# A change to a kernel

A Trainium2 kernel in raw Bass. Each change is traced through the code before it is run; then its result is given, and at the end why.

## The inputs

From the reference program:

~~~python
kernel_name = 'mk_sandwich_d4_jaxref_r8_53e42c'
~~~

The reference program's inputs, by name, type and shape:

~~~text
L0_attn_x: float32 [2, 1024, 512]
L0_attn_Wq: float32 [512, 16, 32]
L0_attn_bq: float32 [16, 32]
L0_attn_Wk: float32 [512, 16, 1]
L0_attn_bk: float32 [16, 1]
L0_attn_Wv: float32 [512, 16, 1]
L0_attn_bv: float32 [16, 1]
L0_ffn_gate_w: float32 [1792, 512]
L0_ffn_gate_su: float32 [1792, 4]
L0_ffn_gate_sv: float32 [4, 512]
L0_ffn_up_w: float32 [1792, 512]
L0_ffn_up_su: float32 [1792, 4]
L0_ffn_up_sv: float32 [4, 512]
L0_ffn_down_w: float32 [512, 1792]
L0_ffn_down_su: float32 [512, 4]
L0_ffn_down_sv: float32 [4, 1792]
L1_attn_Wqkv: float32 [512, 544]
L1_attn_Wo: float32 [512, 512]
L1_ffn_sign: float32 [512, 512]
L1_ffn_scale: float32 []
L2_attn_in_proj_w: float32 [10304, 512]
L2_attn_conv_weight: float32 [6144, 4]
L2_attn_conv_bias: float32 [6144]
L2_attn_dt_bias: float32 [64]
L2_attn_A_log: float32 [64]
L2_attn_D: float32 [64]
L2_attn_norm_weight: float32 [4096]
L2_attn_out_proj_w: float32 [512, 4096]
L2_ffn_scaling0: float32 [512]
L2_ffn_scaling2: float32 [512]
L2_ffn_scaling4: float32 [512]
L2_ffn_bias: float32 [512]
L2_ffn_w1_bits: int32 [512, 512]
L2_ffn_w3_bits: int32 [512, 512]
L3_attn_Wqkv: float32 [512, 384]
L3_attn_bqkv: float32 [384]
L3_attn_Wo: float32 [128, 512]
L3_attn_bo: float32 [512]
L3_ffn_gate_qweight: int32 [64, 1376]
L3_ffn_gate_scales: float16 [4, 1376]
L3_ffn_gate_zeros: int32 [4, 172]
L3_ffn_up_qweight: int32 [64, 1376]
L3_ffn_up_scales: float16 [4, 1376]
L3_ffn_up_zeros: int32 [4, 172]
L3_ffn_down_qweight: int32 [172, 512]
L3_ffn_down_scales: float16 [11, 512]
L3_ffn_down_zeros: int32 [11, 64]
~~~

## The kernel

This version passes the check below. Parts that the changes do not touch are left out, as marked.

~~~python
from contextlib import ExitStack, contextmanager
import numpy as np
import concourse.bass as bass
from concourse import mybir
F32 = mybir.dt.float32
F16 = mybir.dt.float16
I32 = mybir.dt.int32
ALU = mybir.AluOpType
ACT = mybir.ActivationFunctionType
AXX = mybir.AxisListType.X
ds = bass.ds
P = 128
TOK = 2048
NT = TOK // P
NB = 2
TPB = NT // NB
# ... lines 17 to 19 left out
C = 512
KT = C // P
EPS = 1e-5
WS = 64.0
ACTS = 64.0
# ... lines 25 to 27 left out
class Tally:
    def __init__(self, base=0):
        self.base, self.off = base, 0
    def add(self, n=1):
# ... lines 32 to 34 left out
class Chain(Tally):
# ... lines 36 to 44 left out
    def link(self, ins, alone=None):
        self.wait(self.mark(ins))
        if alone:
            alone(self.eng)
@contextmanager
def loop(eng, n, *tallies):
    outside = [(t.base, t.off) for t, _ in tallies]
    with eng.Fori(0, n) as i:
        for (t, per), (base, off) in zip(tallies, outside):
            t.base, t.off = i * per + base + off if per else base + off, 0
        yield i
        for t, per in tallies:
            assert t.off == per, (t.off, per)
    for (t, per), (base, off) in zip(tallies, outside):
        t.base, t.off = base, off + n * per
def build(nc, A, start=0, stop=8):
    yb = 1 if start == 0 else 0
    ctx = ExitStack()
    with ctx:
# ... lines 64 to 68 left out
        xt_hi = sb("xt_hi", [P, KT, TOK], F16)
        xt_lo = sb("xt_lo", [P, KT, TOK], F16)
        ident = sb("ident", [P, P], F32)
        tmp = sb("tmp", [P, 2, C], F32)
        xn = sb("xn", [P, 2, C], F32)
# ... lines 74 to 90 left out
        psum = ctx.enter_context(nc.psum_tensor("psum", [P, 8, 512], F32))
        ps_g = psum[:, 0:4, :]
        ps_y = psum[:, 4:6, :]
        ps_t = psum[:, 6, :].rearrange("p (k c) -> p k c", k=4)
        ps_m = psum[:, 7, :]
# ... lines 96 to 98 left out
        y_sd = sem("y_sd")
        y_rs = sem("y_rs")
        y_norm = sem("y_norm")
        x_new = sem("x_new")
        x_mv = sem("x_mv")
        x_sd = sem("x_sd")
        x_rs = sem("x_rs")
        x_norm = sem("x_norm")
        x_tr = sem("x_tr")
        xt_h = sem("xt_h")
        xt_ok = sem("xt_ok")
# ... lines 110 to 115 left out
        class Tail:
# ... lines 117 to 134 left out
            def act_y_norm(act, r, j, y):
                q = j % 2
                act.wait_ge(y_rs, r + 1)
                nc.scalar.activation(tmp[:, q, :], y, ACT.Identity, bias=rs[:, 0, q, 1:2],
                                     scale=rs[:, 0, q, 0:1]).then_inc(y_norm, 1)
# ... lines 140 to 163 left out
            def act_x_norm(act, n, t, j):
                q = j % 2
                act.wait_ge(x_rs, n + 1)
                nc.scalar.activation(xn[:, q, :], x[:, t, :], ACT.Identity, bias=rs[:, 1, q, 1:2],
                                     scale=rs[:, 1, q, 0:1]).then_inc(x_norm, 1)
# ... lines 169 to 177 left out
            def pe_x(pe, n, j, first=False):
                pe.wait_ge(x_norm, n + 1)
                if not first:
                    pe.wait_ge(xt_ok, n)
                for k in range(KT):
                    last = nc.tensor.transpose(ps_t[:, k, :], xn[:, j % 2, k * P:(k + 1) * P], ident[:, :])
                last.then_inc(x_tr, 1)
            @staticmethod
            def act_hi(act, n, t):
                act.wait_ge(x_tr, n + 1)
                nc.scalar.activation(xt_hi[:, :, ds(t * P, P)], ps_t[:, :, :], ACT.Copy).then_inc(xt_h, 1)
            @staticmethod
            def dve_lo(dve, n, t):
                dve.wait_ge(xt_h, n + 1)
                nc.vector.tensor_tensor(xt_lo[:, :, ds(t * P, P)], ps_t[:, :, :], xt_hi[:, :, ds(t * P, P)],
                                        ALU.subtract).then_inc(xt_ok, 1)
        def y_psum(j):
            return ps_y[:, j % 2, :]
        def dve_group(dve, ch, s, g, y=y_psum, last_layer=False, before=None, tiles=GT):
# ... lines 197 to 330 left out
        def pe_ffn(pe, s, F, gh, gl, uh, ul, dh, dl, hh, hl, w_ok, n_w, base, done=None, last_layer=False, n_down=None):
            pe.wait_ge(w_ok, n_w)
            def group(g):
                pe.wait_ge(xt_ok, g * GT + (NT * s + GT))
# ... lines 335 to 351 left out
                def y_tile(j):
                    r = g * GT + (NT * (s - yb) + j)
                    if j >= 2:
                        pe.wait_ge(y_norm, r - 1)
                    tok = slice(j * P, (j + 1) * P)
                    for f in range(F):
                        if j == 0:
                            pe.wait_ge(hid_lo, g * F + (base + f + 1))
# ... lines 360 to 370 left out
        def act_ffn(act, s, F, hh, base, eps, sg, hd, y=y_psum, last_layer=False, before=None, beside=None):
            def group(g):
                for f in range(F):
# ... lines 374 to 378 left out
                    nc.scalar.activation(sg[:, f % 2, :], ps_g[:, b, :], ACT.Silu, scale=1.0 / WS).then_inc(silu_ok, 1)
                    if f:
                        act.wait_ge(hid_ok, i)
                        nc.scalar.activation(hh[:, f - 1, :], hd[:, (f - 1) % 2, :], ACT.Copy).then_inc(hid_hi, 1)
                    if beside and isinstance(g, int):
                        beside(f)
                act.wait_ge(hid_ok, g * F + (base + F))
                nc.scalar.activation(hh[:, F - 1, :], hd[:, (F - 1) % 2, :], ACT.Copy).then_inc(hid_hi, 1)
# ... lines 387 to 394 left out
            else:
                with act.Fori(0, NG) as g:
                    group(g)
        def dve_ffn(dve, ch, s, F, hh, hl, base, sg, hd, y=y_psum, last_layer=False, beside=None):
            def group(g):
                for f in range(F):
                    i = g * F + (base + f)
# ... lines 402 to 406 left out
                    nc.vector.scalar_tensor_tensor(out=hd[:, f % 2, :], in0=ps_g[:, b + 1, :], scalar=ACTS / WS,
                                                   in1=sg[:, f % 2, :], op0=ALU.mult, op1=ALU.mult).then_inc(hid_ok, 1)
                    if f:
                        dve.wait_ge(hid_hi, i)
                        nc.vector.tensor_tensor(hl[:, f - 1, :], hd[:, (f - 1) % 2, :], hh[:, f - 1, :],
                                                ALU.subtract).then_inc(hid_lo, 1)
                    if beside and isinstance(g, int):
                        beside(f)
                dve.wait_ge(hid_hi, g * F + (base + F))
                nc.vector.tensor_tensor(hl[:, F - 1, :], hd[:, (F - 1) % 2, :], hh[:, F - 1, :],
                                        ALU.subtract).then_inc(hid_lo, 1)
# ... lines 418 to 422 left out
            if beside:
                group(0)
                with loop(dve, NG - 1, (ch, links)) as i:
                    group(i + 1)
            else:
                with loop(dve, NG, (ch, links)) as g:
                    group(g)
        H2, D2 = 32, 16
        QR = 4 * D2
        a2_qs = carve(0, [H2, TPB * P], F16)
# ... lines 433 to 435 left out
        a2_oh = carve(90624, [KT, C], F16)
# ... lines 437 to 439 left out
        a2_ks = carve(107008, [TPB * P], F16)
        a2_kh = carve(109056, [TPB * P], F16)
        a2_kl = carve(111104, [TPB * P], F16)
        VW = 32
        a2_v = carve(127776, [TPB, VW], F32)
        a2_mx = carve(128800, [2, 2, H2], F32)
        a2_z = carve(129312, [P], F16)
        a2_p2 = carve(119072, [4, 4 * P], F32)
        a2_ps = [a2_p[:, 0:4], a2_p[:, 4:8], a2_p2]
        a2_ac = carve(129568, [2, 4 * P], F32)
        a2_ar = carve(113696, [H2, D2], F32)
        a2_ah = carve(115744, [KT, P], F16)
        a2_al = carve(116768, [KT, P], F16)
        a2_mt = carve(117920, [P], F16)
        a2_rd = carve(118176, [H2], F32)
# ... lines 455 to 473 left out
        a2_md = sem("a2_md")
        a2_mc = sem("a2_mc")
        a2_mt_p = sem("a2_mt_p")
        a2_mt_a = sem("a2_mt_a")
        a2_mrow = sem("a2_mrow")
        a2_s = sem("a2_s")
        a2_e = sem("a2_e")
        a2_pv = sem("a2_pv")
        a2_ev = sem("a2_ev")
        a2_at = sem("a2_at")
        a2_o = sem("a2_o")
        a2_tr = sem("a2_tr")
        a2_thi = sem("a2_thi")
        a2_tlo = sem("a2_tlo")
        QS2 = 4 * 5
        QP2 = 4 * 3
        QDMA = 2 * QS2 + 4
        def max_units(t):
            n = (t + 1) * P
            units = []
            for first, w in ((0, min(n, 512)), (512, n - 512)):
# ... lines 495 to 541 stand in the diff
        s3_h = carve(8192, [KT, C], F16)
        s3_l = carve(12288, [KT, C], F16)
        s3_s = carve(16384, [8], F32)
        s3_in = sem("s3_in")
        s3_scale = sem("s3_scale")
        s3_w = sem("s3_w")
        s3_sp = sem("s3_sp")
        s3_eps = sem("s3_eps")
        HS, PS, GS, KC = 64, 64, 8, 4
        HG = HS // GS
        GF = HG * PS
        IW = 2 * GF + 2 * P
        FT = IW // P
        CT = FT - GF // P
        SW = IW // 2
        m4_acc = carve(0, [NT, C], F32)
        m4_wh = carve(32768, [KT, IW + C], F16)
        m4_wl = carve(47104, [KT, IW + C], F16)
# ... lines 560 to 589 left out
        m4_e0 = xn.rearrange("p a (h t) -> p (a h) t", t=P)
# ... lines 591 to 735 left out
        def arena_free(eng, layer):
            if layer > start:
                if layer == 1:
                    eng.wait_ge(xt_ok, 2 * NT)
                else:
                    eng.wait_ge(y_ready, NT * (layer - start - yb))
# ... lines 742 to 747 left out
        def sp_l0_attn(sp):
# ... lines 749 to 751 left out
            row = lambda n, w: A[n].rearrange("a b -> (a b)").rearrange("(o n) -> o n", o=1).broadcast_to([P, w])
            sp.dma_start(b0q.rearrange("p d h -> p (d h)"), row("L0_attn_bq", C)).then_inc(a0_in, 16)
            sp.dma_start(b0[:, D0:2 * D0], row("L0_attn_bk", D0)).then_inc(a0_in, 16)
            sp.dma_start(b0[:, 2 * D0:], row("L0_attn_bv", D0)).then_inc(a0_in, 16)
# ... lines 756 to 772 left out
        def sp_out(sp):
            xout = A["out"].rearrange("b (t p) c -> p (b t) c", p=P)
            for q in range(4):
                if stop > 1:
                    sp.wait_ge(x_new, (stop - start - yb - 1) * NT + (q + 1) * 4)
                else:
                    sp.wait_ge(xt_ok, 2 * NT)
# ... lines 780 to 787 left out
        def pool_l0_ffn(pool):
            for i, (m, k, cols, h_, l_) in enumerate(chunks):
                w = cols.stop - cols.start
                pool.wait_ge(w1_hi, i + 1)
                nc.gpsimd.tensor_tensor(l_, we1[:, i % 2, 0:w], h_, ALU.subtract).then_inc(w1_lo, 1)
# ... lines 793 to 796 left out
        def pe_l0_attn(pe):
            pe.wait_ge(a0_wh, 2)
            with pe.Fori(0, NG) as g:
                pe.wait_ge(xt_ok, g * GT + GT)
# ... lines 801 to 832 left out
        def act_l0_attn(act, ch):
            act.wait_ge(a0_w, 2)
            nc.scalar.activation(w0h, w0, ACT.Copy, scale=WS).then_inc(a0_wh, 1)
            with loop(act, NG, (ch, 0)) as g:
                act.wait_ge(a0_lg, g * 1 + 2)
                nc.scalar.activation(lg0, lg0, ACT.Exp).then_inc(a0_ex, 1)
# ... lines 839 to 845 left out
        def act_l0_ffn(act):
            for i, (m, k, cols, h_, l_) in enumerate(chunks):
                w = cols.stop - cols.start
                act.wait_ge(w1_eff, i + 1)
                nc.scalar.activation(h_, we1[:, i % 2, 0:w], ACT.Copy).then_inc(w1_hi, 1)
            act_ffn(act, 1 - start, F0, hid_h, 0, epsc[:, 1:2], sg1, hd1)
        def dve_x0(dve, ch):
# ... lines 853 to 858 left out
            Tail.dve_lo(dve, NT - 1, NT - 1)
        def dve_l0_attn(dve, ch):
            dve.wait_ge(a0_in, 96)
            nc.vector.tensor_reduce(w0[:, :, 0:D0], w0q, AXX, ALU.add).then_inc(a0_w, 1)
            nc.vector.tensor_reduce(b0[:, 0:D0], b0q, AXX, ALU.add).then_inc(a0_w, 1)
            dve.wait_ge(a0_wh, 1)
            nc.vector.scalar_tensor_tensor(out=w0l, in0=w0, scalar=WS, in1=w0h, op0=ALU.mult,
                                           op1=ALU.subtract).then_inc(a0_wh, 1)
            nc.vector.memset(sc0, 0.0).then_inc(a0_lg, 1)
            with loop(dve, NG, (ch, 16 + 2 * GT)) as g:
                dve.wait_ge(a0_qkv, g + 1)
                psq = ps_m[:, 0:GT * QKV0].rearrange("p (j w) -> p j w", j=GT)
                ch.link(nc.vector.scalar_tensor_tensor(out=qkv0, in0=psq, scalar=1.0 / WS,
                                                       in1=b0.unsqueeze(1).broadcast_to([P, GT, QKV0]),
                                                       op0=ALU.mult, op1=ALU.add))
                ch.link(nc.vector.tensor_tensor(lg0, qkv0[:, :, 0:D0].unsqueeze(3).broadcast_to([P, GT, D0, D0]),
                                                qkv0[:, :, D0:2 * D0].unsqueeze(2).broadcast_to([P, GT, D0, D0]), ALU.mult))
                ch.link(nc.vector.tensor_reduce(mx0, lg0, AXX, ALU.max))
                ch.link(nc.vector.tensor_tensor(lg0, lg0, mx0.unsqueeze(3).broadcast_to([P, GT, D0, D0]), ALU.subtract))
                nc.vector.tensor_scalar(lg0, lg0, float(D0) ** -0.5, None, ALU.mult).then_inc(a0_lg, 1)
                dve.wait_ge(a0_ex, g + 1)
                ch.link(nc.vector.tensor_reduce(sm0, lg0, AXX, ALU.add))
                ch.link(nc.vector.tensor_tensor(pv0, lg0, qkv0[:, :, 2 * D0:].unsqueeze(2).broadcast_to([P, GT, D0, D0]), ALU.mult))
                ch.link(nc.vector.tensor_reduce(o0, pv0, AXX, ALU.add))
                ch.link(nc.vector.reciprocal(sm0, sm0))
                ch.link(nc.vector.tensor_tensor(o0, o0, sm0, ALU.mult))
                ch.link(nc.vector.tensor_reduce(sc0[:, 0, :], o0, AXX, ALU.add))
                ch.link(nc.vector.tensor_scalar(sc0[:, 0, :], sc0[:, 0, :], 1.0 / D0, None, ALU.mult))
                ch.link(nc.vector.tensor_tensor(o0, o0, sc0[:, 0, :].unsqueeze(2).broadcast_to([P, GT, D0]), ALU.subtract))
                ch.link(nc.vector.tensor_tensor(sq0, o0, o0, ALU.mult))
                nc.vector.tensor_reduce(sc0[:, 3, :], sq0, AXX, ALU.add).then_inc(dve_seq, 1); ch.off += 1
                ch.wait(ch.base + ch.off)
                nc.vector.tensor_scalar(sc0[:, 1, :], sc0[:, 3, :], 1.0 / D0, None, ALU.mult).then_inc(a0_var, 1)
                dve.wait_ge(a0_sd, g + 1)
                ch.link(nc.vector.reciprocal(sc0[:, 3, :], sc0[:, 2, :]))
                ch.link(nc.vector.tensor_tensor(o0, o0, sc0[:, 3, :].unsqueeze(2).broadcast_to([P, GT, D0]), ALU.mult))
                for j in range(GT):
                    xv = x[:, g * GT + j, :].rearrange("p (d h) -> p d h", h=H0)
                    v = nc.vector.tensor_tensor(xv, xv, o0[:, j, :].unsqueeze(2).broadcast_to([P, D0, H0]), ALU.add)
                ch.off -= 0
                v.then_inc(x_sd0, 1)
                for j in range(GT):
# ... lines 901 to 904 left out
                    if j:
                        Tail.dve_lo(dve, g * GT + (NT + j - 1), g * GT + (j - 1))
                Tail.dve_lo(dve, g * GT + (NT + GT - 1), g * GT + (GT - 1))
# ... lines 908 to 917 left out
        def sp_l1_attn(sp):
# ... lines 919 to 927 left out
            for b in range(NB):
                sp.wait_ge(a2_klo, 2 * (b + 1))
                if b:
                    sp.wait_ge(y_ready, NT * (s - yb) + TPB * b)
                for rep, src in enumerate((a2_kh, a2_kl, a2_kh, a2_kl)):
                    sp.dma_start(a2_ks[rep * D2:(rep + 1) * D2], src[0:D2]).then_inc(a2_dma, 16)
# ... lines 934 to 936 left out
                for t in range(TPB):
                    sp.wait_ge(a2_mt_a, TPB * b + t + 1)
                    sp.dma_start(a2_qs[QR + 2:QR + 3, :, t * P:(t + 1) * P], a2_mt[0:H2]).then_inc(a2_mrow, 16)
        def q_rows(eng, gg, heads, done):
            for h in heads:
                for rep, src in enumerate((a2_qh, a2_qh, a2_ql, a2_ql)):
                    eng.dma_start(a2_qs[rep * D2:(rep + 1) * D2, h:H2:8, gg * GW:(gg + 1) * GW],
                                  src[h * D2:(h + 1) * D2]).then_inc(done, 16)
        def pool_l1_attn(pool):
            s = 2 - start
            for b in range(NB):
                if b:
                    pool.wait_ge(y_ready, NT * (s - yb) + TPB * b)
                for gg in range(2):
                    pool.wait_ge(a2_qlo, KT * (2 * b + gg + 1))
                    q_rows(pool, gg, range(5, 8), a2_dmp)
        def pe_l1_attn(pe):
            s = 2 - start
            pe.wait_ge(a2_wlo, 3)
            pe.wait_ge(a2_md, 2)
            pe.wait_ge(a2_in, 16 * 7)
            um, ue, uv = Tally(), Tally(), Tally()
# ... lines 959 to 966 stand in the diff
                    last = nc.tensor.matmul(psum[:, bank, a * w:(a + 1) * w], q, a2_ks[0:QR + 2, c:c + w], start=True,
                                            stop=not diag)
                    if diag:
                        last = nc.tensor.matmul(psum[:, bank, (a + 1) * w - P:(a + 1) * w], a2_id, a2_mqk, start=False,
                                                stop=True)
# ... lines 972 to 980 stand in the diff
                    last = nc.tensor.matmul(out, a2_id, a2_mkq.unsqueeze(1).broadcast_to([P, 4, P]), start=False, stop=True)
                last.then_inc(a2_s, 1)
                ue.add()
            def value_units(t, g):
# ... lines 985 to 996 stand in the diff
                    for k in range(KT):
                        cols = ds(b * (TPB * P) + gg * GW, GW)
                        last = three(pe, ps_y[0:D2, gg, :], a2_wh[:, k, C:C + D2], a2_wl[:, k, C:C + D2],
                                     xt_hi[:, k, cols], xt_lo[:, k, cols], k == 0, k == KT - 1)
                    last.then_inc(a2_kp, 1)
                for t in range(TPB):
                    tok = ds(b * (TPB * P) + t * P, P)
                    for k in range(KT):
                        last = three(pe, ps_m[:, t * D2:(t + 1) * D2], xt_hi[:, k, tok], xt_lo[:, k, tok],
                                     a2_wh[:, k, C + D2:], a2_wl[:, k, C + D2:], k == 0, k == KT - 1)
                last.then_inc(a2_vp, 1)
                for gg in range(2):
                    for f in range(KT):
                        if gg:
                            pe.wait_ge(a2_qlo, b * (2 * KT) + (f + 1))
                        for k in range(KT):
                            cols = ds(b * (TPB * P) + gg * GW, GW)
                            fc = slice(f * P, (f + 1) * P)
                            last = three(pe, ps_g[:, f, :], a2_wh[:, k, fc], a2_wl[:, k, fc], xt_hi[:, k, cols],
                                         xt_lo[:, k, cols], k == 0, k == KT - 1)
                        last.then_inc(a2_qp, 1)
                pe.wait_ge(a2_dma, b * (16 * QDMA) + 16 * QDMA)
# ... lines 1019 to 1025 stand in the diff
                        max_unit(t, *u)
                    elif what == "row":
                        if t > 3:
                            pe.wait_ge(a2_mc, b * 4 + (t - 3))
# ... lines 1030 to 1036 stand in the diff
                        alone(pe)
# ... lines 1038 to 1061 stand in the diff
                    elif what == "project":
                        pe.wait_ge(a2_tlo, i + 1)
                        for k in range(KT):
                            last = three(pe, ps_m, a2_ah[:, k, :], a2_al[:, k, :], a2_oh[:, k, :], a2_ol[:, k, :],
# ... lines 1066 to 1072 stand in the diff
            nc.scalar.activation(a2_wh, a2_raw, ACT.Copy, scale=WS).then_inc(a2_whi, 1)
            nc.scalar.activation(a2_oh, a2_rwo, ACT.Copy, scale=WS).then_inc(a2_whi, 1)
            act.sem_inc(a2_e, 2)
            ue = Tally()
            with loop(act, NB, (ue, 8 * sum(t + 1 for t in range(TPB)))) as b:
                for gg in range(2):
                    act.wait_ge(a2_kp, b * 2 + (gg + 1))
                    nc.scalar.activation(a2_kh[0:D2, gg * GW:(gg + 1) * GW], ps_y[0:D2, gg, :], ACT.Copy,
                                         scale=1.0 / WS).then_inc(a2_khi, 1)
                act.wait_ge(a2_vp, b + 1)
                nc.scalar.activation(a2_v[:, :, 0:D2], ps_m[:, 0:TPB * D2].rearrange("p (t d) -> p t d", t=TPB), ACT.Copy,
                                     scale=1.0 / WS).then_inc(a2_vok, 1)
                for gg in range(2):
                    if gg:
                        act.wait_ge(a2_dma, b * (16 * QDMA) + 16 * (4 + QS2))
                        act.wait_ge(a2_dmp, b * (32 * QP2) + 16 * QP2)
                    for f in range(KT):
                        act.wait_ge(a2_qp, b * (2 * KT) + (gg * KT + f + 1))
                        nc.scalar.activation(a2_qh[:, f, :], ps_g[:, f, :], ACT.Copy, scale=0.25 / WS).then_inc(a2_qhi, 1)
                for what, t, *u in steps2():
                    i = b * TPB + t
                    if what == "row":
                        act.wait_ge(a2_mt_p, i + 1)
                        if t:
                            act.wait_ge(a2_mrow, i * 16)
                        nc.scalar.activation(a2_mt[0:H2], ps_m[0:H2, 0:P], ACT.Copy, scale=-1.0).then_inc(a2_mt_a, 1)
                    elif what == "score":
                        act.wait_ge(a2_s, ue(1))
# ... lines 1101 to 1116 stand in the diff
                        Tail.act_y_norm(act, i + NT * (s - yb), t, ps_m)
                    elif what == "x_sd":
# ... lines 1119 to 1126 stand in the diff
            nc.vector.scalar_tensor_tensor(out=a2_wl, in0=a2_raw, scalar=WS, in1=a2_wh, op0=ALU.mult,
                                           op1=ALU.subtract).then_inc(a2_wlo, 1)
            nc.vector.scalar_tensor_tensor(out=a2_ol, in0=a2_rwo, scalar=WS, in1=a2_oh, op0=ALU.mult,
                                           op1=ALU.subtract).then_inc(a2_wlo, 1)
            nc.vector.memset(a2_v, 0.0).then_inc(a2_wlo, 1)
            dve.wait_ge(a2_wlo, 3)
# ... lines 1133 to 1139 stand in the diff
                    nc.vector.scalar_tensor_tensor(out=a2_kl[0:D2, w], in0=ps_y[0:D2, gg, :], scalar=1.0 / WS,
                                                   in1=a2_kh[0:D2, w], op0=ALU.mult, op1=ALU.subtract).then_inc(a2_klo, 1)
                for gg in range(2):
                    for f in range(KT):
                        dve.wait_ge(a2_qhi, b * (2 * KT) + (gg * KT + f + 1))
                        nc.vector.scalar_tensor_tensor(out=a2_ql[:, f, :], in0=ps_g[:, f, :], scalar=0.25 / WS,
                                                       in1=a2_qh[:, f, :], op0=ALU.mult,
                                                       op1=ALU.subtract).then_inc(a2_qlo, 1)
                for what, t, *u in steps2():
# ... lines 1149 to 1155 stand in the diff
                        dve.wait_ge(a2_ms, um(1))
                        nc.vector.tensor_reduce(a2_mx[:, t % 2, c // 512, h0:h0 + heads], src, AXX,
                                                ALU.max).then_inc(a2_md, 1)
                        um.add()
                    elif what == "row" and t > 3:
# ... lines 1161 to 1192 stand in the diff
            sp.dma_start(s3_s[:, 0:1], A["L1_ffn_scale"].broadcast_to([P, 1])).then_inc(s3_scale, 16)
        def act_l1_ffn(act):
            act.wait_ge(s3_in, 16)
            nc.scalar.activation(s3_h, s3_raw, ACT.Copy, scale=WS).then_inc(s3_w, 1)
            act.wait_ge(s3_scale, 16)
            nc.scalar.activation(s3_s[:, 1:2], s3_s[:, 0:1], ACT.Abs).then_inc(s3_sp, 1)
            act.wait_ge(s3_sp, 1)
            nc.scalar.activation(s3_s[:, 2:3], s3_s[:, 1:2], ACT.Exp, scale=-1.0).then_inc(s3_sp, 1)
            act.wait_ge(s3_sp, 2)
            nc.scalar.activation(s3_s[:, 3:4], s3_s[:, 2:3], ACT.Ln, bias=1.0).then_inc(s3_sp, 1)
            act.wait_ge(s3_eps, 4)
            act_group(act, 3 - start, 0, epsc[:, 3:4], tiles=NT)
        def dve_l1_ffn(dve, ch):
            dve.wait_ge(s3_w, 1)
            nc.vector.scalar_tensor_tensor(out=s3_l, in0=s3_raw, scalar=WS, in1=s3_h, op0=ALU.mult,
                                           op1=ALU.subtract).then_inc(s3_w, 1)
            dve.wait_ge(s3_sp, 3)
            nc.vector.scalar_tensor_tensor(out=s3_s[:, 4:5], in0=s3_s[:, 0:1], scalar=0.0, in1=s3_s[:, 3:4],
                                           op0=ALU.max, op1=ALU.add).then_inc(s3_eps, 1)
            dve.wait_ge(s3_eps, 1)
            nc.vector.reciprocal(s3_s[:, 5:6], s3_s[:, 4:5]).then_inc(s3_eps, 1)
# ... lines 1214 to 1218 left out
        def pe_l1_ffn(pe):
            pe.wait_ge(s3_w, 2)
            s = 3 - start
            def y_tile(j):
                pe.wait_ge(xt_ok, j + (NT * s + 1))
                if j >= 2:
                    pe.wait_ge(y_norm, j + (NT * (s - yb) - 1))
                tok = slice(j * P, (j + 1) * P)
                for k in range(KT):
                    last = three(pe, ps_y[:, j % 2, :], xt_hi[:, k, tok], xt_lo[:, k, tok], s3_h[:, k, :],
# ... lines 1229 to 1233 left out
        QI, QS = 2 * KT, 3 * KT
        def sp_l2_attn(sp):
            arena_free(sp, 4)
            row = lambda n: A[n].rearrange("(o n) -> o n", o=1).broadcast_to([P, HS])
            sp.dma_start(m4_dr, A["m4_dt"]).then_inc(m4_cin, 16)
            sp.dma_start(m4_db, row("L2_attn_dt_bias")).then_inc(m4_cin, 16)
            sp.dma_start(m4_na, row("L2_attn_A_log")).then_inc(m4_cin, 16)
# ... lines 1241 to 1244 left out
            def fetch(q, src, at, w):
                sp.dma_start(m4_raw[:, q % 2:q % 2 + 1, 0:w], src[:, ds(at, 1), :]).then_inc(m4_ri[q % 2], 16)
# ... lines 1247 to 1250 left out
            with sp.Fori(0, GS) as gi:
                sp.wait_ge(m4_nwk, gi * 2 + 1)
                sp.dma_start(m4_pn.unsqueeze(1), A["m4_par"][:, ds(gi, 1), :]).then_inc(m4_pi, 16)
# ... lines 1254 to 1259 left out
        def act_piece(act, gi, j):
            act.wait_ge(m4_ri[j % 2], (gi * (QS // 2) + (j // 2 + 1)) * 16)
            q = j % QS
            if q < QI:
                v = nc.scalar.activation(m4_wh[:, q // 2, q % 2 * SW:(q % 2 + 1) * SW], m4_raw[:, j % 2, :], ACT.Copy,
                                         scale=WS)
            else:
                v = nc.scalar.activation(m4_wh[:, q - QI, IW:], m4_raw[:, j % 2, 0:C], ACT.Copy,
                                         scale=m4_nw[:, q - QI:q - QI + 1])
            v.then_inc(m4_whi, 1)
        def dve_piece(dve, gi, j):
# ... lines 1271 to 1276 left out
            nc.vector.scalar_tensor_tensor(out=m4_wl[:, wc[0], wc[1]], in0=raw, scalar=w, in1=m4_wh[:, wc[0], wc[1]],
                                           op0=ALU.mult, op1=ALU.subtract).then_inc(m4_wlo, 1)
        def act_l2_attn(act):
# ... lines 1280 to 1282 left out
            nc.scalar.activation(m4_na, m4_na, ACT.Exp).then_inc(m4_dw, 1)
            nc.scalar.activation(m4_dh, m4_dr, ACT.Copy, scale=WS).then_inc(m4_dw, 1)
            for j in range(QI):
                act_piece(act, 0, j)
            for n in range(2):
# ... lines 1288 to 1290 left out
                nc.scalar.activation(m4_v, m4_v, ACT.Exp, scale=-1.0).then_inc(m4_ta, 1)
# ... lines 1292 to 1295 left out
                nc.scalar.activation(m4_ah[:, hc], m4_u, ACT.Copy).then_inc(m4_ta, 1)
                act.wait_ge(m4_dp, n + 3)
                nc.scalar.activation(m4_v, psum[:, 6, :], ACT.Exp).then_inc(m4_ta, 1)
                act.wait_ge(m4_tv, 4 * n + 4)
            with act.Fori(0, GS) as gi:
                act.wait_ge(m4_gd, gi * 2 + 1)
                act.wait_ge(m4_sk, gi * (CG + 2) + 1)
                nc.scalar.activation(m4_dg, psum[:, 7, 0:NT * HG], ACT.Exp).then_inc(m4_gd, 1)
# ... lines 1304 to 1334 left out
        def act_before(act, gi, x, tiles):
            for i in tiles:
# ... lines 1337 to 1339 left out
                nc.scalar.activation(m4_hb[:, i, KC - 1:], psum[:, BANK[i], :], ACT.Copy,
                                     scale=1.0 / WS).then_inc(m4_hbk, 1)
        def act_gates(act, gi, x):
            def gate(i):
                act.wait_ge(m4_ip, gi * (HF * FT) + (x * FT + i + 1))
                nc.scalar.activation(m4_sg[:, i - CT, :], psum[:, BANK[i], :], ACT.Silu,
                                     scale=1.0 / WS).then_inc(m4_gk, 1)
# ... lines 1347 to 1362 left out
        def decays(act, gi, x, c):
# ... lines 1364 to 1366 left out
            nc.scalar.activation(m4_e[c % 2].rearrange("p h t -> p (h t)"),
                                 psum[:, 0:2, :].rearrange("p a t -> p (a t)"), ACT.Exp).then_inc(m4_ek, 1)
            act.wait_ge(m4_dd, k + 1)
            act.wait_ge(m4_tk, k)
            nc.scalar.activation(m4_de[:, c % 2].rearrange("p i t -> p (i t)"), psum[:, 4, :], ACT.Exp).then_inc(m4_dk, 1)
        def b_tokens(act, gi, x, c):
# ... lines 1373 to 1375 left out
            nc.scalar.activation(m4_bt, psum[:, 3, 0:P], ACT.Copy).then_inc(m4_bk, 1)
# ... lines 1377 to 1382 left out
        def gated(act, gi, x, c):
# ... lines 1384 to 1386 left out
            nc.scalar.activation(m4_yh, m4_sg[:, :, c * P:(c + 1) * P], ACT.Copy).then_inc(m4_yhi, 1)
# ... lines 1388 to 1393 left out
        def dve_l2_attn(dve, ch):
# ... lines 1395 to 1400 left out
            nc.vector.scalar_tensor_tensor(out=m4_dl, in0=m4_dr, scalar=WS, in1=m4_dh, op0=ALU.mult,
                                           op1=ALU.subtract).then_inc(m4_dw, 1)
# ... lines 1403 to 1407 left out
            for n in range(2):
# ... lines 1409 to 1411 left out
                nc.vector.scalar_tensor_tensor(out=by_tile(m4_u), in0=by_tile(ps_m), scalar=1.0 / WS,
                                               in1=m4_db.unsqueeze(1).broadcast_to([P, 8, HS]), op0=ALU.mult,
                                               op1=ALU.add).then_inc(m4_tv, 1)
# ... lines 1415 to 1422 left out
                nc.vector.tensor_tensor(m4_al[:, hc], m4_u, m4_ah[:, hc], ALU.subtract).then_inc(m4_tv, 1)
# ... lines 1424 to 1491 left out
        def masked(dve, ch, gi, x, c):
# ... lines 1493 to 1498 left out
            nc.vector.tensor_tensor(e, e, m4_gm.unsqueeze(1).broadcast_to([P, HG, P]), ALU.mult).then_inc(m4_mk, 1)
        def stepped(dve, gi, x, c):
# ... lines 1501 to 1504 left out
            for n, d in enumerate((m4_dtp, m4_dt2)):
                steps = d[:, ds(gi * HG + (x * 4 + c) * HS, HG)]
# ... lines 1507 to 1544 left out
        def pool_l2_attn(pool):
# ... lines 1546 to 1548 left out
            def spread(gi, j):
                pool.wait_ge(m4_sp, gi * CG + (j + 1))
                alone(pool)
                heads = [a[:, ds(gi * HG + (j * HS), HG)].unsqueeze(2) for a in (m4_ah, m4_al)]
# ... lines 1553 to 1728 left out
        def sp_l2_ffn(sp):
            arena_free(sp, 5)
            row = lambda n: A[n].rearrange("(o n) -> o n", o=1).broadcast_to([P, C])
# ... lines 1732 to 1760 left out
        def act_l2_ffn(act):
# ... lines 1762 to 1764 left out
            with act.Fori(0, NG) as g:
                for f in range(KT):
                    act.wait_ge(s5_h, g * KT + (f + 1))
                    nc.scalar.activation(s5_hh[:, f, :], ps_g[:, f, :], ACT.Copy,
                                         scale=s5_s2[:, f:f + 1]).then_inc(s5_hhi, 1)
# ... lines 1770 to 1794 left out
        def sp_l3_ffn(sp):
            arena_free(sp, 7)
            sp.dma_start(sh7, A["shifts"]).then_inc(sh7_in, 16)
            for i, (m, k, rows) in enumerate(pieces7):
                name, _, _, w = mats7[m]
# ... lines 1800 to 1808 left out
        def dve_l3_ffn(dve, ch):
# ... lines 1810 to 1814 left out
            def piece(i):
                m, k, rows = pieces7[i]
                _, h_, l_, w = mats7[m]
# ... lines 1818 to 1840 left out
        def act_l3_ffn(act):
            def piece(i):
                m, k, rows = pieces7[i]
                _, h_, l_, w = mats7[m]
# ... lines 1845 to 1849 left out
            def to_f16(g):
                def go(j):
# ... lines 1852 to 1854 left out
                    nc.scalar.activation(y7[:, j % 2, :], ps_y[:, j % 2, :], ACT.Copy,
                                         scale=1.0 / (WS * ACTS)).then_inc(y_ready, 1)
# ... lines 1857 to 1863 left out
        def sp_l3_attn(sp):
            arena_free(sp, 6)
            row = lambda n, a, w: A[n][a:a + w].rearrange("(o n) -> o n", o=1).broadcast_to([P, w])
# ... lines 1867 to 1959 left out
        def pe_l3_attn(pe):
# ... lines 1961 to 1978 left out
            for b in range(NB):
                with pe.Fori(0, NG // NB) as gb:
                    g = gb + b * (NG // NB)
                    def scores(j):
                        i = g * GT + j
                        bank = 2 * (j % 2)
# ... lines 1985 to 2015 left out
        def _(sp):
# ... lines 2017 to 2035 left out
        def _(pool):
# ... lines 2037 to 2045 left out
        def _(pe):
# ... lines 2047 to 2064 left out
        def _(act):
# ... lines 2066 to 2084 left out
        def _(dve):
# ... lines 2086 to 2103 left out
def constants():
# ... lines 2105 to 2107 left out
    hi = slope.astype(np.float16)
    lo = (slope - hi.astype(np.float32)).astype(np.float16)
# ... lines 2110 to 2169 left out
def kernel(**inputs):
# ... lines 2171 to 2174 left out
    A = {k: nc.dram_tensor(k, a.shape, mybir.dt.from_np(a.dtype), kind="ExternalInput").ap()
         for k, a in arrays.items()}
    A["out"] = nc.dram_tensor("out", (2, 1024, 512), F32, kind="ExternalOutput").ap()
    build(nc, A)
    return run_bass_kernel_spmd(nc, [arrays], core_ids=[0]).results[0]["out"]
~~~

## The check

Each version is built for the chip and then run in the instruction-level simulator with its race detector on. The run must end, and the outputs must be finite and agree with the reference within bounds. A version can fail by a data race, a semaphore race, a deadlock, NaN or inf, wrong values, a read of memory that it has not written, or a refusal by the build. The simulator fills memory that was never written with NaN and refuses most reads of bytes that still belong to an earlier tile.

## Change 1, to the kernel above

~~~diff
--- before.py
+++ after.py
@@ -495,47 +495,37 @@
                 if w > 0:
                     units += [(h, 512 // w, first, w) for h in range(0, H2, 512 // w)]
             return units
+        TAIL2 = (("heads0", 1), ("heads1", 4), ("turn", 6), ("project", 9), ("y_stats", 10), ("y_sd", 11), ("y_scale", 12),
+                 ("y_norm", 13), ("add", 15), ("x_sd", 16), ("x_scale", 17), ("x_norm", 18), ("x", 20), ("hi", 21),
+                 ("lo", 22))
         def steps2():
             steps = [("max", 0, u) for u in range(len(max_units(0)))] + [("row", 0)]
             todo = [("max", t, u) for t in range(1, TPB) for u in range(len(max_units(t)))]
-            rows = 1
             for t in range(TPB):
                 n = 8 * (t + 1)
                 near = sum(m[1] == t + 1 for m in todo)
-                count = 0
+                count, rowed = 0, t + 1 == TPB
+                steps.append(("tile", t))
+                at = [(what, i * (n - 1) // 22 if n < 23 else i) for what, i in TAIL2] if t else []
                 for i in range(n):
-                    if i == 0:
-                        steps.append(("tile", t))
-                    while todo and count < near * (i + 1) * 1.3 / n:
-                        if todo[0][1] > t + 2 or (todo[0][1] == t + 2 and rows < t + 2 and count >= near + 2):
-                            break
+                    while todo and count < min(near, near * (i + 1) * 1.12 / n):
                         steps.append(todo.pop(0))
                         count += 1
-                    if rows < t + 2 and t + 1 < TPB and count >= near + 1 and (t == 0 or i >= 14):
-                        steps.append(("row", t + 1))
-                        rows += 1
                     steps.append(("score", t, i))
-                    if i % 4 == 1:
+                    if i % 4 == 2:
                         if i >= 4:
                             steps.append(("value", t, i // 4 - 1))
+                            if i // 4 == t + 1:
+                                steps.append(("evacuate", t, 0))
                         elif t:
                             steps.append(("value", t - 1, 2 * t - 1))
-                            steps.append(("evacuate", t - 1))
-                    if i % 4 == 3:
-                        if t and i < 16:
-                            steps.append((("heads", "turn", "project", "x")[i // 4], t - 1))
-                        if t and i == 11:
-                            steps.append(("y_sd", t - 1))
-                    if t and i in (12, 13, 14):
-                        steps.append((("y_norm", "x_sd", "x_norm")[i - 12], t - 1))
-                while todo and todo[0][1] == t + 1:
-                    steps.append(todo.pop(0))
-                if rows < t + 2 and t + 1 < TPB:
-                    steps.append(("row", t + 1))
-                    rows += 1
+                            steps.append(("evacuate", t - 1, 1))
+                    steps += [(what, t - 1) for what, j in at if j == i]
+                    if not rowed and count == near and i >= min(n - 1, 22):
+                        steps.append(("row", t + 1))
+                        rowed = True
             t = TPB - 1
-            return steps + [("value", t, 2 * t + 1), ("evacuate", t), ("heads", t), ("turn", t), ("project", t),
-                             ("y_sd", t), ("y_norm", t), ("x_sd", t), ("x_norm", t), ("x", t)]
+            return steps + [("value", t, 2 * t + 1), ("evacuate", t, 1)] + [(what, t) for what, _ in TAIL2]
         MU = sum(len(max_units(t)) for t in range(TPB))
         EU = 8 * sum(t + 1 for t in range(TPB))
         s3_raw = carve(0, [KT, C], F32)
@@ -959,8 +949,8 @@
             ahead = [sum(len(max_units(v)) for v in range(t + 1)) for t in range(TPB)]
             def max_unit(t, u):
                 h0, heads, c, w = max_units(t)[u]
-                bank = um.off % 2
-                pe.wait_ge(a2_md, um(1))
+                bank = um.off % 3
+                pe.wait_ge(a2_md, um.base + max(um.off, 2))
                 for a in range(heads):
                     q = a2_qs[0:QR + 2, h0 + a, t * P:(t + 1) * P]
                     diag = c + w == (t + 1) * P
@@ -972,9 +962,9 @@
                 last.then_inc(a2_ms, 1)
                 um.add()
             def score_unit(t, i):
-                k, h4 = i // 8, i % 8
-                pe.wait_ge(a2_e, ue(1))
-                out = psum[:, 2 + i % 2, :]
+                k, h4 = i // 4 % (t + 1), i // 4 // (t + 1) * 4 + i % 4
+                pe.wait_ge(a2_e, ue.base + max(ue.off, 2))
+                out = psum[:, 3 + ue.off % 3, :]
                 last = nc.tensor.matmul(out, a2_ks[0:QR + 3, k * P:(k + 1) * P],
                                         a2_qs[0:QR + 3, h4 * 4:h4 * 4 + 4, t * P:(t + 1) * P], start=True, stop=(k < t))
                 if k == t:
@@ -985,12 +975,11 @@
                 uv.add()
                 pe.wait_ge(a2_e, uv.base * 4 + (uv.off * 4 + 2))
                 for j in range(4):
-                    last = nc.tensor.matmul(psum[j * VW:(j + 1) * VW, 4 + g % 2, :], a2_v[:, g // 2, :],
+                    last = nc.tensor.matmul(psum[j * VW:(j + 1) * VW, 6, :], a2_v[:, g % (t + 1), :],
                                             a2_ps[(t * (t + 1) + g) % 3][:, j, :], start=False, stop=True, skip_group_check=True)
                 last.then_inc(a2_pv, 1)
             def zeros():
-                for bank in (4, 5):
-                    nc.tensor.matmul(psum[:, bank, :], a2_z, a2_oh[:, 0, :], start=True, stop=True, skip_group_check=True)
+                nc.tensor.matmul(psum[:, 6, :], a2_z, a2_oh[:, 0, :], start=True, stop=True, skip_group_check=True)
             with loop(pe, NB, (um, MU), (ue, EU), (uv, EU // 4)) as b:
                 pe.wait_ge(xt_ok, b * TPB + (NT * s + TPB))
                 for gg in range(2):
@@ -1019,7 +1008,6 @@
                 pe.wait_ge(a2_dmp, b * (32 * QP2) + 32 * QP2)
                 pe.wait_ge(a2_qlo, b * (2 * KT) + 2 * KT)
                 pe.wait_ge(a2_vok, b + 1)
-                zeros()
                 for what, t, *u in steps2():
                     i = b * TPB + t
                     if what == "max":
@@ -1030,7 +1018,7 @@
                         else:
                             pe.wait_ge(a2_md, b * MU + (ahead[t] + 2))
                         if t >= 2:
-                            pe.wait_ge(y_norm, i + (NT * (s - yb) - 1))
+                            pe.wait_ge(xt_ok, i + (NT * (s + 1) - 1))
                         nc.tensor.transpose(ps_m[0:H2, 0:P], a2_mx[:, t % 2, 0, :], ident[:, :]).then_inc(a2_mt_p, 1)
                     elif what == "tile":
                         pe.wait_ge(a2_mrow, i * 16 + 16)
@@ -1038,24 +1026,28 @@
                     elif what == "score":
                         score_unit(t, *u)
                     elif what == "value":
-                        if t and u[0] == 0:
-                            pe.wait_ge(a2_ev, i)
+                        if u[0] % (t + 1) == 0:
+                            if t or u[0]:
+                                pe.wait_ge(a2_ev, i * 2 + u[0] // (t + 1))
                             zeros()
                         value_units(t, *u)
-                    elif what == "heads":
-                        pe.wait_ge(a2_ev, i + 1)
-                        if t:
-                            pe.wait_ge(xt_ok, i + NT * (s + 1))
-                        pe.wait_ge(a2_mt_a, b * TPB + min(t + 2, TPB))
-                        for bank in range(2):
-                            for h in range(4):
-                                last = nc.tensor.transpose(psum[:, 6 + bank, h * P:(h + 1) * P],
-                                                           a2_ac[:, bank, h * P:(h + 1) * P], ident[:, :])
+                    elif what in ("heads0", "heads1"):
+                        half = int(what[-1])
+                        pe.wait_ge(a2_ev, i * 2 + (half + 1))
+                        if half:
+                            pe.wait_ge(a2_o, i * 2 + 1)
+                        else:
+                            pe.wait_ge(a2_mt_a, b * TPB + min(t + 2, TPB))
+                            if t == TPB - 1:
+                                pe.wait_ge(xt_ok, i + NT * (s + 1))
+                        for h in range(4):
+                            last = nc.tensor.transpose(psum[:, 7, h * P:(h + 1) * P],
+                                                       a2_ac[:, half, h * P:(h + 1) * P], ident[:, :])
                         last.then_inc(a2_at, 1)
                     elif what == "turn":
-                        pe.wait_ge(a2_o, i + 1)
+                        pe.wait_ge(a2_o, i * 2 + 2)
                         for k in range(KT):
-                            last = nc.tensor.transpose(ps_t[:, k, :],
+                            last = nc.tensor.transpose(ps_m[:, k * P:(k + 1) * P],
                                                        a2_ar[:, 8 * k:8 * k + 8, :].rearrange("p h d -> p (h d)"),
                                                        ident[:, :])
                         last.then_inc(a2_tr, 1)
@@ -1066,7 +1058,11 @@
                                          k == 0, k == KT - 1)
                         last.then_inc(y_ready, 1)
                     elif what == "x":
-                        Tail.pe_x(pe, i + NT * (s + 1), t)
+                        pe.wait_ge(x_norm, i + (NT * (s + 1) + 1))
+                        for k in range(KT):
+                            last = nc.tensor.transpose(ps_m[:, k * P:(k + 1) * P], xn[:, t % 2, k * P:(k + 1) * P],
+                                                       ident[:, :])
+                        last.then_inc(x_tr, 1)
         def act_l1_attn(act):
             s = 2 - start
             act.wait_ge(a2_in, 16 * 7)
@@ -1101,16 +1097,19 @@
                         group = t * (t + 1) + u[0] // 4
                         if group >= 3:
                             act.wait_ge(a2_pv, b * (EU // 4) + (group - 2))
+                        nc.scalar.activation(a2_ps[group % 3][:, u[0] % 4, :], psum[:, 3 + ue.off % 3, :],
+                                             ACT.Exp).then_inc(a2_e, 1)
                         ue.add()
-                        nc.scalar.activation(a2_ps[group % 3][:, u[0] % 4, :], psum[:, 2 + u[0] % 2, :], ACT.Exp).then_inc(a2_e, 1)
                     elif what == "evacuate":
-                        act.wait_ge(a2_pv, b * (EU // 4) + (t + 1) * (t + 2))
+                        half = u[0]
+                        act.wait_ge(a2_pv, b * (EU // 4) + (t * (t + 1) + (half + 1) * (t + 1)))
                         if t:
-                            act.wait_ge(a2_at, i)
-                        nc.scalar.activation(a2_ac, psum[:, 4:6, :], ACT.Copy).then_inc(a2_ev, 1)
+                            act.wait_ge(a2_at, i * 2 + (half - 1))
+                        nc.scalar.activation(a2_ac[:, half, :], psum[:, 6, :], ACT.Copy).then_inc(a2_ev, 1)
                     elif what == "turn":
                         act.wait_ge(a2_tr, i + 1)
-                        nc.scalar.activation(a2_ah, ps_t, ACT.Copy, scale=ACTS).then_inc(a2_thi, 1)
+                        nc.scalar.activation(a2_ah.rearrange("p k c -> p (k c)"), ps_m, ACT.Copy,
+                                             scale=ACTS).then_inc(a2_thi, 1)
                     elif what == "y_sd":
                         Tail.act_y_sd(act, i + NT * (s - yb), t, epsc[:, 1:2])
                     elif what == "y_norm":
@@ -1119,8 +1118,10 @@
                         Tail.act_x_sd(act, i + NT * (s + 1), t)
                     elif what == "x_norm":
                         Tail.act_x_norm(act, i + NT * (s + 1), i, t)
-                    elif what == "x":
-                        Tail.act_hi(act, i + NT * (s + 1), i)
+                    elif what == "hi":
+                        act.wait_ge(x_tr, i + (NT * (s + 1) + 1))
+                        nc.scalar.activation(xt_hi[:, :, ds(i * P, P)], ps_m.rearrange("p (k c) -> p k c", k=KT),
+                                             ACT.Copy).then_inc(xt_h, 1)
         def dve_l1_attn(dve, ch):
             s = 2 - start
             dve.wait_ge(a2_whi, 2)
@@ -1133,7 +1134,7 @@
             nc.vector.memset(a2_v[:, :, D2:D2 + 1], 1.0)
             nc.vector.memset(a2_z, 0.0).then_inc(a2_md, 2)
             um = Tally()
-            with loop(dve, NB, (um, MU), (ch, TPB * 5)) as b:
+            with loop(dve, NB, (um, MU), (ch, TPB * 6)) as b:
                 for gg in range(2):
                     dve.wait_ge(a2_khi, b * 2 + (gg + 1))
                     w = slice(gg * GW, (gg + 1) * GW)
@@ -1149,7 +1150,7 @@
                     i = b * TPB + t
                     if what == "max":
                         h0, heads, c, w = max_units(t)[u[0]]
-                        src = psum[:, um.off % 2, 0:heads * w].rearrange("p (h c) -> p h c", h=heads)
+                        src = psum[:, um.off % 3, 0:heads * w].rearrange("p (h c) -> p h c", h=heads)
                         if u[0] == 0 and t >= 2:
                             dve.wait_ge(a2_mt_p, i - 1)
                             alone(dve)
@@ -1161,32 +1162,33 @@
                         dve.wait_ge(a2_md, um(2))
                         mx = a2_mx[:, t % 2, 0, :]
                         nc.vector.tensor_tensor(mx, mx, a2_mx[:, t % 2, 1, :], ALU.max).then_inc(a2_mc, 1)
-                    elif what == "heads":
-                        dve.wait_ge(a2_at, i + 1)
-                        v = [psum[:, 6 + bank, :].rearrange("p (h j w) -> p h j w", h=4, j=4) for bank in range(2)]
-                        rd = a2_rd.rearrange("p (a h j) -> p a h j", a=2, h=4)
-                        nc.vector.reciprocal(rd[:, 0], v[0][:, :, :, D2])
-                        ch.link(nc.vector.reciprocal(rd[:, 1], v[1][:, :, :, D2]))
-                        for bank in range(2):
-                            o = a2_ar[:, bank * 16:bank * 16 + 16, :].rearrange("p (j h) d -> p h j d", h=4)
-                            last = nc.vector.tensor_tensor(o, v[bank][:, :, :, 0:D2],
-                                                           rd[:, bank].unsqueeze(3).broadcast_to([P, 4, 4, D2]), ALU.mult)
-                        last.then_inc(a2_o, 1)
+                    elif what in ("heads0", "heads1"):
+                        half = int(what[-1])
+                        dve.wait_ge(a2_at, i * 2 + (half + 1))
+                        v = ps_m.rearrange("p (h j w) -> p h j w", h=4, j=4)
+                        rd = a2_rd[:, half * 16:half * 16 + 16].rearrange("p (h j) -> p h j", h=4)
+                        ch.link(nc.vector.reciprocal(rd, v[:, :, :, D2]))
+                        o = a2_ar[:, half * 16:half * 16 + 16, :].rearrange("p (j h) d -> p h j d", h=4)
+                        nc.vector.tensor_tensor(o, v[:, :, :, 0:D2], rd.unsqueeze(3).broadcast_to([P, 4, 4, D2]),
+                                                ALU.mult).then_inc(a2_o, 1)
                     elif what == "turn":
                         dve.wait_ge(a2_thi, i + 1)
-                        nc.vector.scalar_tensor_tensor(out=a2_al, in0=ps_t, scalar=ACTS, in1=a2_ah, op0=ALU.mult,
+                        nc.vector.scalar_tensor_tensor(out=a2_al.rearrange("p k c -> p (k c)"), in0=ps_m, scalar=ACTS,
+                                                       in1=a2_ah.rearrange("p k c -> p (k c)"), op0=ALU.mult,
                                                        op1=ALU.subtract).then_inc(a2_tlo, 1)
-                    elif what == "project":
+                    elif what == "y_stats":
                         Tail.dve_y_stats(dve, ch, i + NT * (s - yb), t, ps_m)
-                    elif what == "y_sd":
+                    elif what == "y_scale":
                         Tail.dve_y_scale(dve, ch, i + NT * (s - yb), t)
-                    elif what == "y_norm":
+                    elif what == "add":
                         Tail.dve_add(dve, i + NT * (s - yb), i, t)
                         Tail.dve_x_stats(dve, ch, i + NT * (s - yb), i + NT * (s + 1), i, t)
-                    elif what == "x_sd":
+                    elif what == "x_scale":
                         Tail.dve_x_scale(dve, ch, i + NT * (s + 1), t)
-                    elif what == "x":
-                        Tail.dve_lo(dve, i + NT * (s + 1), i)
+                    elif what == "lo":
+                        dve.wait_ge(xt_h, i + (NT * (s + 1) + 1))
+                        nc.vector.tensor_tensor(xt_lo[:, :, ds(i * P, P)], ps_m.rearrange("p (k c) -> p k c", k=KT),
+                                                xt_hi[:, :, ds(i * P, P)], ALU.subtract).then_inc(xt_ok, 1)
         def sp_l1_ffn(sp):
             arena_free(sp, 3)
             sp.dma_start(s3_raw, A["L1_ffn_sign"].rearrange("(k p) n -> p k n", p=P)).then_inc(s3_in, 16)
~~~

### Trace

1. The hunks in diff order.
 - `steps2`: a new step order with `TAIL2`. "evacuate" gains a half, "heads" splits in two, and "hi"/"lo" are separate.
 - `max_unit`: PSUM banks 0-2 instead of 0-1, with a new `a2_md` bound.
 - `score_unit`: banks 3-5, k and h4 re-mapped, with a new `a2_e` bound.
 - `value_units`/`zeros`: bank 6 only, `a2_v` index g % (t+1).
 - PE batch start: `zeros()` removed. PE row: `xt_ok` replaces `y_norm`.
 - PE value, heads, turn, x: `a2_ev`, `a2_at` and `a2_o` count two per tile, and every transpose goes to `ps_m` (bank 7).
 - ACT: score bank, half evacuation, turn and "hi" read `ps_m`.
 - DVE: link count 6 per tile, max bank, heads by halves, turn and "lo" read `ps_m`.

2. Step lists. `max_units` gives 8, 16, 32, 32, 40, 48, 64, 64 units. For t=0, near=16 and n=8. The bound 16·(i+1)·1.12/8 reaches 16 at i=7, so count equals near there and row 1 is emitted. For t=7, near=0 and `rowed` starts True. Each tile's maxima therefore precede its row, and no unit is lost.

3. Values. For t=0, i=6 emits value 0 and evacuate half 0. At t=1, i=2, value (0,1) and evacuate half 1 follow. For general t, i//4 = t+1 gives g=t, the last k of half 0. At t=7 the closing list adds g=15. The half/k order agrees with `k = i // 4 % (t + 1)` and with `a2_v[:, g % (t + 1), :]`.

4. Are heads still in place? h4 = 4·half + j, and a score covers heads 4·h4..4·h4+3, so partition block j, column block h is head 16·half + 4j + h. The output uses `a2_ar[:, half * 16:...]` with "(j h)", the same head. The layout closes.

5. Max banks. `a2_md` starts at 2. Unit off=3 reuses bank 0 and needs unit 0 read, md ≥ 3, which is `um.base + max(um.off, 2)`. Off=303 needs unit 300 read, count 303. At batch 1 the base already includes 304 units. Scores follow the same sum with `a2_e` starting at 2. ACT now reads `3 + ue.off % 3` before `ue.add()`, matching PE.

6. Bank 6. `zeros()` for tile i, half h waits `a2_ev` ≥ 2i+h, which counts every earlier half evacuated. For t=0, half 0 in batch 1 there is no wait, but PE already passed heads1 of tile 7 with `a2_ev` ≥ 16. The zeroing matmul starts the bank with start=True over 128 partitions, and the values add with start=False. ACT overwrites `a2_ac[:, half]` after `a2_at` ≥ 2i+half-1, exactly the previous tile's same half. This closes.

7. Bank 7 inside a batch. heads1 waits `a2_o` 2i+1 and turn waits 2i+2. Project waits `a2_tlo`, posted after both readers of the turned data. x waits `x_norm`, downstream of y_norm's read of `ps_m`. Row t waits `xt_ok` ≥ i+47 (s=2, NT(s+1)=48), meaning tiles through i-2 have finished "lo". For row 2 in batch 0 that is 49, tile 0's "lo", emitted at step i=15 of tile 1 just before the row. heads0 follows the row copy through `a2_mt_a`, and tile 7 waits `xt_ok` ≥ i+48 itself. No cycle appears in the emitted order.

8. DVE count. Old heads had one link, new heads have one per half, so 5 becomes 6 per tile. `rd` is linked before the multiply. The `a2_ar` halves are rewritten only after `a2_thi` of the previous tile was met on DVE, which itself follows `a2_tr`. This closes.

9. Bank 7 across the batch boundary. Tile 7 of batch 0 ends with x, hi, lo. PE writes `ps_m` through the four transposes and increments `x_tr`. ACT then waits `x_tr` and reads `ps_m` into `xt_hi`. DVE waits `xt_h` and reads `ps_m` into `xt_lo`, posting `xt_ok` = 48+8 = 56. Is PE held until 56?

10. After the x transposes PE starts b=1 with `pe.wait_ge(xt_ok, b * TPB + (NT * s + TPB))`, value 8+32+8 = 48. That is the previous layer's total, since this layer's tile i waits elsewhere at i+48 for its predecessors. It is already met. PE then issues K projections into `ps_y[0:D2, gg, :]`, banks 4 and 5, with no further wait. Next comes `three(pe, ps_m[:, t * D2:(t + 1) * D2], ...)`, which writes bank 7, again with no wait in the printed loop. The first later wait is `pe.wait_ge(a2_qlo, ...)` at gg=1, after the V writes.

11. Does an indirect path order it? PE's last waits in batch 0 are `a2_tlo`, then `x_norm` for tile 7. Both fire before ACT's "hi" and DVE's "lo". Neither `x_tr` nor PE's program order tells PE that the readers finished. The K matmuls read batch 1 columns and write banks 4-5, so they carry no dependency. Before the change, x went to `ps_t` in bank 6, while `ps_m` was last read by y_stats and y_norm, which `x_norm` covers. Bank 6 was rewritten only after the later `a2_qlo` waits. Moving x to `ps_m` removed that cover.

12. The overlap is on the same bytes: V writes columns 0..127 of bank 7 on all partitions, while hi and lo read all 512 columns. The Trainium skill (PSUM page) states that the hardware does not arbitrate a TensorE write against a ScalarE or VectorE access to one bank and quadrant. It asks for a semaphore guard by bank. The K matmuls give probable time distance but no order. Each engine runs its own `Fori`, and the tallies carried across batches show counts doing the ordering; no barrier is printed.

13. Remaining places. Bank 4/5 reuse by K in batch 1 follows all exps, through the last value wait on `a2_e`. Banks 0-3 for Q follow the maxima, counted by the row waits. The next layer waits `xt_ok` per tile before using PSUM. All operands keep legal engines, and ACT/DVE outputs from these steps go to SBUF.

14. Weighing: lists, counts and bank rotations hold, and no deadlock or build refusal shows. The one fault is the batch 1 V projection into bank 7 against tile 7's "hi" and "lo" reads. It is unordered on every schedule, though in time the reads may well end first. A race detector working from ordering should report it, so a data race is forecast. A detector that looks only at overlap in time is what would leave room for a pass.

Verdict before the run: it fails with a data race (chance of passing: 17 in 100).

### Result

The version failed with a data race.

~~~text
PsumBankConflict: PSUM bank conflict (core 0): PE WRITE(psum) and the earlier DVE READ(psum) both use PSUM bank 7, partitions 0-31, and nothing orders them: the earlier instruction is DVE instruction #1013 and engine PE is only synchronized with DVE instructions through #1012.
Prior Instruction I-17898 : DVE TensorTensor out=[dt.float16@xt_lo_set:R[DVE_tmp_17905][[8192, 128], [2048, 4], [1, 128]]] in=[dt.float32@psum_set+3584:[[4096, 128], [1, 512]], dt.float16@xt_hi_set:R[DVE_tmp_17903][[8192, 128], [2048, 4], [1, 128]]] op=AluOpType.subtract  update:S[xt_ok]++1
Current Instruction I-2493 :  PE Matmult out=[dt.float32@psum_set+3584:[[4096, 128], [1, 16]]] in=[dt.float16@arena_set+41488:[[68426, 128], [1, 16]], dt.float16@xt_hi_set:R[PE_tmp_2491][[8192, 128], [1, 128]]] start_tensor_calc=True stop_tensor_calc=False tile_size=(128, 128) tile_position=(0, 0) 
~~~

## Trying a fix

Steps 9 to 12 found this fault. PE's write to bank 7, 16 columns wide, is the batch 1 V projection; DVE #1013 is tile 7's subtract into `xt_lo`, posting `xt_ok` 56. PE's waits cover only #1012, so it needs `xt_ok` ≥ 56 before V.

~~~diff
--- before.py
+++ after.py
@@ -989,4 +989,5 @@
                                      xt_hi[:, k, cols], xt_lo[:, k, cols], k == 0, k == KT - 1)
                     last.then_inc(a2_kp, 1)
+                pe.wait_ge(xt_ok, b * TPB + NT * (s + 1))
                 for t in range(TPB):
                     tok = ds(b * (TPB * P) + t * P, P)
~~~

The wait asks for 48 in batch 0 and 56 in batch 1, so both "hi" and "lo" of tile 7 precede the V writes. PE has already issued every transpose those counts need, so no cycle arises, and the next `xt_ok` increments depend on later PE work. K projections stay ahead of the wait in banks 4 and 5, whose exps are covered. The main risk is a second fault in batch 1 that the first one hid. Chance of passing: 85 in 100.

The patched version passed the check.

The pass confirms that the added `xt_ok` wait orders the V writes after tile 7's readers; the patched version was not run on a chip. It cures the fault and keeps the whole change. It gives up the overlap of the V projection with "hi" and "lo" of tile 7, while the K projections stay ahead of the wait. In batch 0, where this fault does not arise, the wait before the K projections asks for 40, and the added one for 48. The printed lines show no other place to mend.

## Why change 1 failed

The deciding rule is the check's bank ordering: a TensorE write and a VectorE read of one PSUM bank on the same partitions need an order between them. The Trainium skill's PSUM page agrees: the hardware does not arbitrate, and a collision gives error 1004 and wrong reads. On a chip the result could be wrong if the accesses meet. The K matmuls make that less likely without preventing it (not run). Before the change, `x_norm` covered the readers of `ps_m`.

The trace in hindsight. Steps 9 to 11 decided it.

Step 13 is false in "Banks 0-3 for Q follow the maxima": maxima use banks 0-2, and bank 3 holds scores. PE's `a2_e` wait before the last values covers bank 3.

The pass of the patched version, which adds one wait, shows that the checker finds nothing against the lists, counts and rotations of steps 2 to 8. Step 14's doubt about a detector that looks only at overlap in time is settled: the message argues from missing synchronization. Step 12's time distance rested partly on `three`, whose body is left out.

To carry over. When a PSUM tile's last readers move to another bank inside a batch loop, check the first write to that bank in the next batch against those readers' completion counts, since a wait that covered the bank's old readers may fire before the new ones.
